# A change to a kernel

A Trainium2 kernel in Tile. Each change is traced through the code before it is run; then its result is given, and at the end why.

## The inputs

From the reference program:

~~~python
kernel_name = 'mk_xattn_ffn_d1_seqx_r2_228e2e'
~~~

The reference program's inputs, by name, type and shape:

~~~text
x: float32 [8, 1024, 1024]
ctx_2048: float32 [8, 64, 1024]
mask_BxS2_bk0: bool [8, 64]
L0_ffn_weight: float32 [1024, 1024]
L0_ffn_lora_A: float32 [8, 16, 1024]
L0_ffn_lora_B: float32 [8, 1024, 16]
L0_ffn_router_w: float32 [8, 1024]
~~~

## The kernel

This version passes the check below.

~~~python
import math
from contextlib import ExitStack
import concourse.bass as bass
import concourse.tile as tile
from concourse import mybir
from concourse.bass import ts
from concourse.masks import make_identity
from concourse._compat import with_exitstack
F32 = mybir.dt.float32
U32 = mybir.dt.uint32
U8 = mybir.dt.uint8
AF = mybir.ActivationFunctionType
ALU = mybir.AluOpType
AX = mybir.AxisListType
P = 128
EPS = 1e-5
NEG = 1e30
SCALING = 2.0
@with_exitstack
def kernel_body(
    ctx: ExitStack,
    tc: tile.TileContext,
    x: bass.AP,
    mem: bass.AP,
    mask: bass.AP,
    w_t: bass.AP,
    ar_t: bass.AP,
    lb: bass.AP,
    out: bass.AP,
):
    nc = tc.nc
    B, S, D = x.shape
    M = mem.shape[1]
    O = w_t.shape[1]
    ER = lb.shape[0]
    E = ar_t.shape[1] - ER
    R = ER // E
    KD = D // P
    HB = 512
    NH = O // HB
    NT = B * S // P
    TPB = S // P
    QD = D // 4
    NB = 32
    xf = x.rearrange("b s d -> (b s) d")
    of = out.rearrange("b s d -> (b s) d")
    memf = mem.rearrange("b m d -> (b m) d")
    NP = NT // 2
    NQ = NP // 2
    PPB = TPB // 2
    KH = KD // 2
    HK = KH // 2
    HH = HB // 2
    const = ctx.enter_context(tc.tile_pool(name="const", bufs=1))
    xpool = ctx.enter_context(tc.tile_pool(name="xpool", bufs=10))
    ring = ctx.enter_context(tc.tile_pool(name="ring", bufs=6))
    turned = ctx.enter_context(tc.tile_pool(name="turned", bufs=2))
    sums = ctx.enter_context(tc.tile_pool(name="sums", bufs=1))
    memp = ctx.enter_context(tc.tile_pool(name="memp", bufs=2))
    small = ctx.enter_context(tc.tile_pool(name="small", bufs=1))
    dram = ctx.enter_context(tc.tile_pool(name="dram", bufs=3, space=bass.MemoryType.DRAM))
    ps_at = ctx.enter_context(tc.tile_pool(name="ps_at", bufs=1, space=bass.MemoryType.PSUM))
    ps_rt = ctx.enter_context(tc.tile_pool(name="ps_rt", bufs=1, space=bass.MemoryType.PSUM))
    ps_pp = ctx.enter_context(tc.tile_pool(name="ps_pp", bufs=6, space=bass.MemoryType.PSUM))
    mm, tt = nc.tensor.matmul, nc.vector.tensor_tensor
    def bank_of(name: str):
        return ps_pp.tile([P, HB], F32, tag="pp", name=name)
    def load_blocked(dst, rows):
        v = rows.rearrange("(t i) d -> i t d", i=NB)
        for q in range(4):
            nc.sync.dma_start(
                out=dst[q * NB : (q + 1) * NB], in_=v[:, :, q * QD : (q + 1) * QD]
            )
    def transpose_blocked(dst, src):
        nc.vector.transpose(
            dst.rearrange("p k (t i) -> p t k i", i=NB),
            src.rearrange("p t (k i) -> p t k i", i=NB),
        )
    xts, xss, mems = {}, {}, {}
    def load_xs(u: int):
        xss[u] = []
        for r in range(2):
            xs = ring.tile([P, 4, QD], F32, tag="ring", name=f"xs_{u}_{r}")
            load_blocked(xs, xf[(2 * u + r) * P : (2 * u + r + 1) * P, :])
            xss[u].append(xs)
    def load_xt(u: int):
        xts[u] = []
        for r in range(2):
            xt = xpool.tile([P, D], F32, tag="xt", name=f"xt_{u}_{r}")
            nc.sync.dma_start(out=xt, in_=xf[(2 * u + r) * P : (2 * u + r + 1) * P, :])
            xts[u].append(xt)
    def load_mem(b: int, halves=(0, 1)):
        if b not in mems:
            mems[b] = memp.tile([2 * M, D], F32, tag="mem", name=f"mem_{b}")
        for h in halves:
            nc.sync.dma_start(out=mems[b][h * M : (h + 1) * M, :], in_=mem[b])
    art_sb = const.tile([P, KD, ER + E], F32, name="art_sb")
    art_v = ar_t.rearrange("(q k i) c -> q i k c", q=4, i=NB)
    wt_v = w_t.rearrange("(q k i) o -> q i k o", q=4, i=NB)
    blk = {}
    def load_w(kh: int, oh: int):
        w = const.tile([P, KH, HB], F32, name=f"w{kh + 1}{oh + 1}")
        for q in range(4):
            nc.sync.dma_start(
                out=w[q * NB : (q + 1) * NB, :, :],
                in_=wt_v[q][:, kh * KH : (kh + 1) * KH, ts(oh, HB)],
            )
        blk[kh + 1, oh + 1] = w
    load_xt(0)
    load_mem(0, (0,))
    mask_u8 = const.tile([P, B, M], U8, name="mask_u8")
    nc.sync.dma_start(
        out=mask_u8.rearrange("p b m -> p (b m)"),
        in_=mask.rearrange("b m -> (b m)").partition_broadcast(P),
    )
    load_mem(0, (1,))
    for q in range(4):
        nc.sync.dma_start(out=art_sb[q * NB : (q + 1) * NB, :, :], in_=art_v[q])
    load_xt(1)
    load_w(0, 0)
    load_w(1, 1)
    load_w(0, 1)
    lb_sb = const.tile([ER, O], F32, name="lb_sb")
    nc.sync.dma_start(out=lb_sb, in_=lb)
    load_w(1, 0)
    load_xs(2)
    load_xt(2)
    ident = const.tile([P, P], F32, name="ident")
    make_identity(nc, ident)
    eps_sb = const.tile([P, 2], F32, name="eps_sb")
    nc.gpsimd.memset(eps_sb[:, 0:1], EPS)
    nc.gpsimd.memset(eps_sb[:, 1:2], EPS * D)
    iota_e = const.tile([P, 2, E], F32, name="iota_e")
    for e in range(E):
        nc.gpsimd.memset(iota_e[:, :, e : e + 1], float(e))
    biases, valids = {}, {}
    def mask_bias(b: int):
        biases[b] = memp.tile([P, M], F32, tag="bias", name=f"bias_{b}")
        nc.vector.tensor_copy(biases[b], mask_u8[:, b, :])
        valids[b] = memp.tile([P, 1], F32, tag="valid", name=f"valid_{b}")
        nc.vector.tensor_reduce(valids[b], biases[b], AX.X, ALU.max)
        nc.vector.tensor_scalar(biases[b], biases[b], NEG, -NEG, ALU.mult, ALU.add)
    def keep_warm(count: int, src):
        idle = bank_of("idle")
        n = src.shape[-1]
        for _ in range(count):
            mm(idle[:, :n], ident, src, start=True, stop=True)
    def row_stats(mv, src, name: str, parts: int = P):
        st = small.tile([P, D // HB, 6], F32, tag="st", name=f"st_{name}")
        for c in range(D // HB):
            nc.vector.bn_stats(st[:parts, c, :], src[:, ts(c, HB)])
        nc.vector.bn_aggr(mv, st[:parts])
    sts, stds = {}, {}
    def x_sums(u: int):
        sm = small.tile([P, 2, 1], F32, tag="sm", name=f"sm_{u}")
        nm = small.tile([P, 2, 1], F32, tag="nm", name=f"nm_{u}")
        for r in range(2):
            nc.scalar.activation(
                nowhere, xts[u][r], AF.Identity, accum_out=sm[:, r, :]
            )
        nc.scalar.mul(nm, sm, -1.0 / D)
        stds[u] = nm
    def x_squares(u: int):
        ss = small.tile([P, 2, 1], F32, tag="ss", name=f"ss_{u}")
        for r in range(2):
            nc.scalar.activation(
                nowhere, xts[u][r], AF.Square, bias=stds[u][:, r, :],
                accum_out=ss[:, r, :],
            )
        stds[u] = ss
    def x_root(u: int):
        ss = stds[u]
        stds[u] = small.tile([P, 2, 1], F32, tag="std_att", name=f"std_att{u}")
        nc.scalar.activation(stds[u], ss, AF.Sqrt, bias=eps_sb[:, 1:2])
    def x_stats(u: int):
        x_sums(u)
        x_squares(u)
        x_root(u)
    xmv = {}
    def x_stats_vector(u: int, r: int):
        if r == 0:
            xmv[u] = small.tile([P, 2, 2], F32, tag="mv_att", name=f"mv_att{u}", bufs=2)
        row_stats(xmv[u][:, r, :], xts[u][r], f"att{u}_{r}")
    def x_std(u: int):
        mv = xmv.pop(u)
        stds[u] = small.tile([P, 2, 1], F32, tag="std_att", name=f"std_att{u}")
        nc.scalar.activation(
            stds[u], mv[:, :, 1:2], AF.Sqrt, bias=eps_sb[:, 1:2], scale=float(D)
        )
    junk = const.tile([P, D], mybir.dt.bfloat16, name="junk")
    nowhere = junk
    fts = {}
    def f_sums(u: int):
        sm = small.tile([P, 2, 1], F32, tag="smf", name=f"smf_{u}")
        nm = small.tile([P, 2, 1], F32, tag="nmf", name=f"nmf_{u}")
        for r in range(2):
            nc.scalar.activation(
                nowhere, xts[u][r], AF.Identity, accum_out=sm[:, r, :]
            )
        nc.scalar.mul(nm, sm, -1.0 / D)
        fts[u] = nm
    def f_squares(u: int):
        nm = fts[u]
        ss = small.tile([P, 2, 1], F32, tag="ssf", name=f"ssf_{u}")
        for r in range(2):
            nc.scalar.activation(
                nowhere, xts[u][r], AF.Square, bias=nm[:, r, :], accum_out=ss[:, r, :]
            )
        fts[u] = nm, ss
    def f_std(u: int):
        nm, ss = fts[u]
        std = small.tile([P, 2, 1], F32, tag="stdf", name=f"stdf_{u}")
        nc.scalar.activation(std, ss, AF.Sqrt, bias=eps_sb[:, 0:1], scale=1.0 / D)
        fts[u] = nm, std
    def f_rows(u: int):
        nm, std = fts.pop(u)
        rstd = small.tile([P, 2, 1], F32, tag="rstdf", name=f"rstdf_{u}")
        nc.vector.reciprocal(rstd, std)
        nmr = small.tile([P, 2, 1], F32, tag="nmrf", name=f"nmrf_{u}")
        tt(nmr, nm, rstd, ALU.mult)
        for r in range(2):
            h = ring.tile([P, D], F32, tag="ring", name=f"h_{u}_{r}")
            hss.setdefault(u, []).append(h)
            nc.scalar.activation(
                h, xts[u][r], AF.Identity, bias=nmr[:, r, :], scale=rstd[:, r, :]
            )
        norm_send(u)
    def blocked(src):
        return src.rearrange("p (q k i) -> p k q i", q=4, i=NB)
    mcs, mem_ts = {}, {}
    def centre_mem(b: int, chunks: bool):
        m = mems[b]
        if (b, "mv") not in mcs:
            mv = small.tile([P, 2], F32, tag="mv_mem", name=f"mv_mem_{b}", bufs=2)
            row_stats(mv[:M], m[:M], f"mem_{b}", M)
            mcs[b, "mv"] = mv
        mc = ring.tile([P, D], F32, tag="ring", name=f"memc_{b}_{chunks}")
        nc.vector.tensor_scalar(
            mc[:M].rearrange("p (k q i) -> p k q i", q=4, i=NB) if chunks else mc[:M],
            blocked(m[:M]) if chunks else m[:M],
            mcs[b, "mv"][:M, 0:1],
            None,
            ALU.subtract,
        )
        return mc
    def void_mem(b: int):
        nc.scalar.activation(mems[b], mems[b], AF.Identity, scale=valids[b])
    def turn_mem_pe(b: int, chunks: bool):
        mc = centre_mem(b, chunks)
        mt = memp.tile([P, KD, M], F32, tag="memT", name=f"memT_{b}_{chunks}", bufs=1)
        tr = ps_at.tile([P, KD, M], F32, tag="at", name=f"trm_{b}_{chunks}")
        for k in range(KD):
            nc.tensor.transpose(tr[:, k, :], mc[:M, ts(k, P)], ident[:M, :M])
        nc.scalar.copy(mt, tr)
        mem_ts[b, chunks] = mt
    def send_mem(b: int):
        mc = centre_mem(b, False)
        mcs[b] = dram.tile([M, D], F32, tag="md", name=f"md_{b}", bufs=2)
        nc.sync.dma_start(out=mcs[b], in_=mc[:M])
        void_mem(b)
        msr = ring.tile([P, D], F32, tag="ring", name=f"ms_{b}")
        ms = msr[:, : M // NB * QD].rearrange("p (t c) -> p t c", c=QD)
        load_blocked(ms, mcs[b])
        mcs[b, "ms"] = ms
    def turn_mem(b: int):
        mt = memp.tile([P, KD, M], F32, tag="memT", name=f"memT_{b}_True", bufs=1)
        transpose_blocked(mt, mcs[b, "ms"])
        mem_ts[b, True] = mt
    x_ts, scs, ps, pts, ros, hds, hss = {}, {}, {}, {}, {}, {}, {}
    def transpose_pe(parts, src, name: str):
        for c in range(2):
            v = bank_of(f"tr_{name}_{c}").rearrange("p (k i) -> p k i", i=P)
            for k in range(KH):
                nc.tensor.transpose(v[:, k, :], src[:, ts(c * KH + k, P)], ident)
            nc.scalar.copy(parts[c], v)
    def xT_tile(u: int, r: int):
        t = ring.tile([P, KD, P], F32, tag="ring", name=f"xT_{u}_{r}")
        x_ts.setdefault(u, []).append(t)
        return t
    def att_turn_pe(u: int, r: int):
        t = xT_tile(u, r)
        transpose_pe((t[:, :KH, :], t[:, KH:, :]), xts[u][r], f"x{u}_{r}")
    def att_turn(u: int):
        for r in range(2):
            transpose_blocked(xT_tile(u, r), xss[u][r])
    def att_scores(u: int):
        mt = mem_ts[u // PPB, u > 1]
        sct = ps_at.tile([2 * M, P], F32, tag="at", name=f"sct_{u}")
        for k in range(KD):
            for r in range(2):
                mm(
                    sct[r * M : (r + 1) * M, :], mt[:, k, :], x_ts[u][r][:, k, :],
                    start=(k == 0), stop=(k == KD - 1),
                )
        scs[u] = small.tile([2 * M, P], F32, tag="tp", name=f"scts_{u}", bufs=2)
        nc.scalar.copy(scs[u], sct)
    def att_rstd(u: int):
        sts[u] = small.tile([P, 2, 1], F32, tag="rstd_att", name=f"rstd_att{u}")
        nc.vector.reciprocal(sts[u], stds.pop(u))
    def att_sc(u: int):
        sc = ps_at.tile([P, 2, M], F32, tag="at", name=f"sc_{u}")
        nc.tensor.transpose(sc.rearrange("p j m -> p (j m)"), scs.pop(u), ident)
        scs[u] = sc
    def att_exp(u: int):
        b, rstd, sc = u // PPB, sts.pop(u), scs.pop(u)
        s = small.tile([P, 2, M], F32, tag="s", name=f"s_{u}")
        for r in range(2):
            nc.vector.scalar_tensor_tensor(
                s[:, r, :], sc[:, r, :], rstd[:, r, :], biases[b], ALU.mult, ALU.add
            )
        mx = small.tile([P, 2], F32, tag="mx", name=f"mx_{u}")
        nc.vector.tensor_reduce(mx, s, AX.X, ALU.max, negate=True)
        den = small.tile([P, 2], F32, tag="den", name=f"den_{u}")
        for r in range(2):
            nc.scalar.activation(
                s[:, r, :], s[:, r, :], AF.Exp, bias=mx[:, r : r + 1],
                accum_out=den[:, r : r + 1],
            )
        ps[u] = s, den
    def att_divide(u: int):
        s, den = ps[u]
        rden = small.tile([P, 2], F32, tag="rden", name=f"rden_{u}")
        nc.vector.reciprocal(rden, den)
        tt(s, s, rden.unsqueeze(2).to_broadcast([P, 2, M]), ALU.mult)
        ps[u] = s
    def att_turn_p(u: int):
        ptp = ps_at.tile([2 * M, P], F32, tag="at", name=f"ptp_{u}")
        nc.tensor.transpose(ptp, ps.pop(u).rearrange("p j m -> p (j m)"), ident)
        pts[u] = small.tile([2 * M, P], F32, tag="tp", name=f"pt_{u}", bufs=2)
        nc.scalar.copy(pts[u], ptp)
    def att_readout(u: int):
        m = mems[u // PPB]
        for c in range(NH):
            for r in range(2):
                ro = bank_of(f"ro_{u}_{c}_{r}")
                rows = slice(r * M, (r + 1) * M)
                mm(ro, pts[u][rows, :], m[rows, ts(c, HB)], start=True, stop=True)
                ros[u, c, r] = ro
    def att_add_tile(u: int, r: int):
        for c in range(NH):
            add(u, ros.pop((u, c, r)), r, c)
    def att_add(u: int):
        for r in range(2):
            att_add_tile(u, r)
    nst = {}
    def norm_stats(u: int, r: int, at_once: bool = True):
        mv = small.tile([P, 2], F32, tag=f"mv_ffn{r}", name=f"mv_ffn{u}_{r}")
        row_stats(mv, xts[u][r], f"ffn{u}_{r}")
        nst[u, r] = mv
        if at_once:
            norm_std(u, r)
    def norm_std(u: int, r: int):
        mv = nst[u, r]
        std = small.tile([P, 1], F32, tag=f"std_ffn{r}", name=f"std_ffn{u}_{r}")
        nc.scalar.activation(std, mv[:, 1:2], AF.Sqrt, bias=eps_sb[:, 0:1])
        nst[u, r] = mv, std
    def norm_rows(u: int, r: int, here: bool):
        mv, std = nst.pop((u, r))
        rstd = small.tile([P, 1], F32, tag=f"rstd_ffn{r}", name=f"rstd_ffn{u}_{r}")
        nc.vector.reciprocal(rstd, std)
        h = ring.tile([P, D], F32, tag="ring", name=f"h_{u}_{r}")
        hss.setdefault(u, []).append(h)
        if here:
            nc.vector.tensor_scalar(
                h.rearrange("p (k q i) -> p k q i", q=4, i=NB), blocked(xts[u][r]),
                mv[:, 0:1], rstd, ALU.subtract, ALU.mult,
            )
            return
        nmr = small.tile([P, 1], F32, tag=f"nmr{r}", name=f"nmr{u}_{r}")
        nc.vector.scalar_tensor_tensor(nmr, mv[:, 0:1], -1.0, rstd, ALU.mult, ALU.mult)
        nc.scalar.activation(h, xts[u][r], AF.Identity, bias=nmr, scale=rstd)
    def norm_send(u: int):
        hds[u] = dram.tile([2 * P, D], F32, tag="hd", name=f"hd_{u}")
        hs_in, hss[u] = hss[u], []
        for r in range(2):
            nc.sync.dma_start(out=hds[u][r * P : (r + 1) * P, :], in_=hs_in[r])
        for r in range(2):
            hs = ring.tile([P, 4, QD], F32, tag="ring", name=f"hs_{u}_{r}")
            load_blocked(hs, hds[u][r * P : (r + 1) * P, :])
            hss[u].append(hs)
    has, hbs, pas, axls, axwts, sms = {}, {}, {}, {}, {}, {}
    def h_tiles(u: int):
        has[u] = turned.tile([P, 2, KH, P], F32, tag="hA", name=f"hA_{u}")
        hbs[u] = turned.tile([P, 2, KH, P], F32, tag="hB", name=f"hB_{u}", bufs=3)
    def rt_turn_pe(u: int, r: int):
        if r == 0:
            h_tiles(u)
        transpose_pe((has[u][:, r], hbs[u][:, r]), hss[u][r], f"h{u}_{r}")
    def rt_turn_tile(u: int, r: int):
        if r == 0:
            h_tiles(u)
        half = KH * NB
        for t, c in ((has[u], 0), (hbs[u], half)):
            transpose_blocked(t[:, r], hss[u][r][:, :, c : c + half])
    def rt_turn(u: int):
        for r in range(2):
            rt_turn_tile(u, r)
    def rt_low_rank(u: int):
        for r in range(2):
            rt_low_rank_tile(u, r)
    def rt_low_rank_tile(u: int, r: int):
        if r == 0:
            pas[u] = ps_rt.tile([P, 2, ER + E], F32, tag="rt", name=f"pa_{u}")
        pa = pas[u]
        for k in range(KD):
            h = (has[u] if k < KH else hbs[u])[:, r, k % KH, :]
            mm(pa[:, r, :], h, art_sb[:, k, :], start=(k == 0), stop=(k == KD - 1))
        if r == 1:
            axls[u] = small.tile([P, 2, ER + E], F32, tag="axl", name=f"axl_{u}", bufs=1)
            nc.scalar.copy(axls[u], pas.pop(u))
    def rt_top(u: int):
        axl = axls[u]
        top = small.tile([P, 2, 8], F32, tag="top", name=f"top_{u}")
        idx = small.tile([P, 2, 8], U32, tag="idx", name=f"idx_{u}")
        for r in range(2):
            nc.vector.max(top[:, r, :], axl[:, r, ER : ER + E])
        dl = small.tile([P, 2, 1], F32, tag="dl", name=f"dl_{u}")
        tt(dl, top[:, :, 1:2], top[:, :, 0:1], ALU.subtract)
        e2 = small.tile([P, 2, 1], F32, tag="e2", name=f"e2_{u}")
        nc.scalar.activation(e2, dl, AF.Exp)
        for r in range(2):
            nc.vector.max_index(idx[:, r, :], top[:, r, :], axl[:, r, ER : ER + E])
        idf = small.tile([P, 2, 2], F32, tag="idf", name=f"idf_{u}")
        nc.vector.tensor_copy(idf, idx[:, :, 0:2])
        we = small.tile([P, 2, E], F32, tag="we", name=f"we_{u}")
        we2 = small.tile([P, 2, E], F32, tag="we2", name=f"we2_{u}")
        for t, i in ((we, 0), (we2, 1)):
            tt(t, iota_e, idf[:, :, i : i + 1].to_broadcast([P, 2, E]), ALU.is_equal)
        w1 = small.tile([P, 2, 1], F32, tag="w1", name=f"w1_{u}")
        nc.vector.tensor_scalar(w1, e2, 1.0, None, ALU.add)
        nc.vector.reciprocal(w1, w1)
        w2 = small.tile([P, 2, 1], F32, tag="w2", name=f"w2_{u}")
        tt(w2, w1, e2, ALU.mult)
        for t, w in ((we, w1), (we2, w2)):
            tt(t, t, w.to_broadcast([P, 2, E]), ALU.mult)
        tt(we, we, we2, ALU.add)
        for r in range(2):
            ax_e = axl[:, r, :ER].rearrange("p (e r) -> p e r", r=R)
            tt(ax_e, ax_e, we[:, r, :].unsqueeze(2).to_broadcast([P, E, R]), ALU.mult)
    def rt_turn_low_rank(u: int):
        axl = axls.pop(u)
        trw = ps_rt.tile([ER, 2, P], F32, tag="rt", name=f"trw_{u}")
        for r in range(2):
            nc.tensor.transpose(trw[:, r, :], axl[:, r, :ER], ident)
        axwts[u] = small.tile([ER, 2, P], F32, tag="axwt", name=f"axwt_{u}", bufs=2)
        nc.scalar.copy(axwts[u], trw)
    def block_sums(outs, a11, a12, a21, a22):
        s1, s2, s3, s4 = outs
        def one():
            tt(s1, a21, a22, ALU.add)
            tt(s2, s1, a11, ALU.subtract)
        def two():
            tt(s4, a12, s2, ALU.subtract)
            tt(s3, a11, a21, ALU.subtract)
        return one, two
    def rt_sums(u: int):
        sms[u] = sums.tile([P, 2, KH, P], F32, tag="s14", name=f"s14_{u}", bufs=2)
        s2, s3 = [
            sums.tile([P, 2, HK, P], F32, tag=f"s{i}", name=f"s{i}_{u}").rearrange(
                "p h k i -> p (h k) i"
            )
            for i in (2, 3)
        ]
        outs = sss[u] = sms[u][:, 0], s2, s3, sms[u][:, 1]
        ha, hb = has[u], hbs[u]
        for do in block_sums(outs, ha[:, 0], hb[:, 0], ha[:, 1], hb[:, 1]):
            do()
    sss = {}
    w11, w21, w22, w12 = blk[1, 1], blk[2, 1], blk[2, 2], blk[1, 2]
    t2, t3, t4 = [const.tile([P, KH, HB], F32, name=f"t{i}") for i in (2, 3, 4)]
    t1 = w12
    def weight_sums(*todo):
        for k in range(KH):
            for o, x1, x2, op in todo:
                tt(o[:, k, :], x1[:, k, :], x2[:, k, :], op)
    quarters = {}
    def quarter(w, i: int, j: int):
        return w[:, i * HK : (i + 1) * HK, j * HH : (j + 1) * HH]
    def quarter_sums(name: str, w):
        b11, b12, b21, b22 = [quarter(w, i, j) for i in (0, 1) for j in (0, 1)]
        q2, q3, q4 = [
            const.tile([P, HK, HH], F32, name=f"{name}_{i}") for i in (2, 3, 4)
        ]
        tt(q3, b22, b12, ALU.subtract)
        tt(q2, q3, b11, ALU.add)
        tt(b12, b12, b11, ALU.subtract)
        tt(q4, b21, q2, ALU.subtract)
        quarters[name] = b11, b21, b22, b12, q2, q3, q4
    def add(u: int, bank, r: int, c: int):
        xc = xts[u][r][:, ts(c, HB)]
        tt(xc, bank, xc, ALU.add)
    def lora(u: int, bank, r: int, c0: int, n: int):
        mm(bank, axwts[u][:, r, :], lb_sb[:, c0 : c0 + n], start=False, stop=True,
           skip_group_check=True)
    def block(bank, a, w, start: bool, between=None, after: int = 0):
        n = a.shape[1]
        if between and not isinstance(between, dict):
            between = {after: between}
        for k in range(n):
            mm(bank, a[:, k, :], w[:, k, :], start=(start and k == 0), stop=(k == n - 1),
               skip_group_check=True)
            if between and k in between:
                between[k]()
    pps = {}
    def product(u: int, i: int, between=None, after: int = 0):
        if i == 1:
            pps[u] = bank_of(f"b5_{u}") if u < 2 else None, bank_of(f"ch_{u}")
        b5, chain = pps[u]
        if i == 1:
            block(chain, has[u][:, 0], w11, True, between, after)
        elif i == 5:
            block(b5, sms[u][:, 0], t1, True, between, after)
        elif i == 6:
            block(chain, sss[u][1], t2, False, between, after)
        elif i == 7:
            block(chain, sss[u][2], t3, False, between, after)
        else:
            lora(u, chain, 1, HB, HB)
    def product_add(u: int, i: int):
        b5, chain = pps[u]
        if i == 5:
            add(u, b5, 1, 1)
            add(u, b5, 0, 1)
        else:
            add(u, chain, *{1: (0, 0), 6: (0, 1), 7: (1, 0), 8: (1, 1)}[i])
    L2 = {2: (0, 0), 3: (0, 1), 4: (1, 0), 5: (None, 1)}
    def joint_plain(i: int, p: int, between=None, after: int = 0):
        r, c = L2[i]
        bank = bank_of(f"j{i}_{p}")
        a, w = {
            2: (hbs[p][:, 0], w21), 3: (sms[p][:, 1], w22), 4: (hbs[p][:, 1], t4)
        }[i]
        block(bank, a, w, True, between, after)
        lora(p, bank, r, c * HB, HB)
        return lambda: add(p, bank, r, c)
    jss = {}
    def joint_sums(i: int, u: int):
        tags = "s2", "s3", "q3", "q4"
        outs = [
            sums.tile([P, 2, HK, P], F32, tag=t, name=f"{t}_j{i}_{u}") for t in tags
        ]
        of_pair = sms if i == 5 else hbs
        up, lo = of_pair[u], of_pair[u + 1]
        for r, j in ((0, 5), (1, 3)) if i == 5 else ((0, 2), (1, 4)):
            jss[j] = [o[:, r] for o in outs]
        return block_sums(
            outs, up[:, :, :HK], up[:, :, HK:], lo[:, :, :HK], lo[:, :, HK:]
        )
    def joint(i: int, u: int, hooks):
        v = u + 1
        r, c = L2[i]
        a, d = [
            {2: hbs[p][:, 0], 3: sms[p][:, 1], 4: hbs[p][:, 1], 5: sms[p][:, 0]}[i]
            for p in (u, v)
        ]
        s1, s2, s3, s4 = jss.pop(i)
        name = {2: "w21", 3: "w22", 4: "t4", 5: "t1"}[i]
        b11, b21, b22, q1, q2, q3, q4 = quarters[name]
        lower, upper = bank_of(f"jl{i}_{u}"), bank_of(f"ju{i}_{u}")
        p2, p5, p4, chain = [b[:, k * HH : (k + 1) * HH] for b in (upper, lower) for k in (0, 1)]
        def to_x(p, src, first: int, n: int):
            cols = slice(c * HB + first, c * HB + first + n)
            for row in (0, 1) if r is None else (r,):
                xc = xts[p][row][:, cols]
                tt(xc, src, xc, ALU.add)
        def part(p, k: int, src):
            to_x(p, src, k * HH, HH)
        def low(p, bank, k: int):
            if r is not None:
                lora(p, bank, r, c * HB + k * HH, HH)
        def hook(step: int):
            for do in hooks.get(step, ()):
                do()
        block(p4, d[:, HK:], q4, True)
        low(v, p4, 0)
        hook(1)
        block(chain, a[:, :HK], b11, True)
        part(u, 0, chain)
        hook(2)
        block(p2, a[:, HK:], b21, True)
        low(u, p2, 0)
        hook(3)
        block(p5, s1, q1, True)
        part(v, 1, p5)
        hook(4)
        block(chain, s2, q2, False)
        part(u, 1, chain)
        hook(5)
        block(p5, s4, b22, False)
        low(u, p5, 1)
        hook(6)
        block(chain, s3, q3, False)
        part(v, 0, chain)
        to_x(u, upper, 0, HB)
        hook(7)
        def end():
            low(v, chain, 1)
            to_x(v, lower, 0, HB)
        return end
    def store(u: int, r: int, cols=slice(0, D)):
        nc.sync.dma_start(
            out=of[(2 * u + r) * P : (2 * u + r + 1) * P, cols], in_=xts[u][r][:, cols]
        )
    def start():
        keep_warm(8, ident)
        for r in range(2):
            x_stats_vector(0, r)
            att_turn_pe(0, r)
        keep_warm(5, ident)
        turn_mem_pe(0, False)
        mask_bias(0)
        x_std(0)
        void_mem(0)
        keep_warm(2, ident)
        att_rstd(0)
        att_scores(0)
        att_sc(0)
        att_exp(0)
        x_stats_vector(1, 0)
        att_turn_pe(1, 0)
        att_divide(0)
        att_turn_p(0)
        att_readout(0)
        x_stats_vector(1, 1)
        x_std(1)
        att_turn_pe(1, 1)
        att_add_tile(0, 0)
        norm_stats(0, 0)
        att_add_tile(0, 1)
        norm_rows(0, 0, True)
        norm_stats(0, 1)
        att_scores(1)
        keep_warm(2, w11[:, 0, :])
        rt_turn_pe(0, 0)
        norm_rows(0, 1, True)
        att_rstd(1)
        att_sc(1)
        att_exp(1)
        product(0, 1)
        rt_turn_pe(0, 1)
        att_divide(1)
        att_turn_p(1)
        rt_low_rank(0)
        nc.scalar.mul(lb_sb, lb_sb, SCALING)
        product_add(0, 1)
        rt_sums(0)
        att_readout(1)
        weight_sums((t3, w22, w12, ALU.subtract), (t2, t3, w11, ALU.add))
        product(0, 6)
        rt_top(0)
        product_add(0, 6)
        rt_turn_low_rank(0)
        weight_sums((t1, w12, w11, ALU.subtract))
        product(0, 7)
        att_add_tile(1, 0)
        product_add(0, 7)
        norm_stats(1, 0)
        att_add_tile(1, 1)
        norm_rows(1, 0, True)
        norm_stats(1, 1)
        product(0, 5)
        product(0, 8)
        product_add(0, 5)
        norm_rows(1, 1, True)
        rt_turn_pe(1, 0)
        turn_mem_pe(0, True)
        product(1, 1)
        product_add(0, 8)
        rt_turn_pe(1, 1)
        x_stats(2)
        att_turn(2)
        product_add(1, 1)
        rt_low_rank(1)
        rt_sums(1)
        att_scores(2)
        load_xs(3)
        load_xt(3)
        load_mem(1)
        product(1, 6, lambda: att_sc(2))
        att_rstd(2)
        att_exp(2)
        att_turn(3)
        rt_top(1)
        product_add(1, 6)
        att_divide(2)
        product(1, 5, lambda: att_turn_p(2), 2)
        rt_turn_low_rank(1)
        weight_sums((t4, w21, t2, ALU.subtract))
        product_add(1, 5)
        product(1, 7)
        product_add(1, 7)
        att_readout(2)
        product(1, 8)
        att_add(2)
        product_add(1, 8)
    def norm(u: int):
        for r in range(2):
            norm_rows(u, r, False)
        norm_send(u)
    def first_joint():
        end = joint_plain(3, 0)
        x_stats(3)
        for r in range(2):
            norm_stats(2, r)
        norm(2)
        end()
        att_scores(3)
        end = joint_plain(3, 1, lambda: att_sc(3))
        att_rstd(3)
        att_exp(3)
        end()
        att_divide(3)
        load_xs(4)
        load_xt(4)
        end = joint_plain(2, 0, lambda: att_turn_p(3), 1)
        mask_bias(1)
        send_mem(1)
        end()
        att_readout(3)
        end = joint_plain(2, 1)
        att_add(3)
        rt_turn(2)
        end()
        for r in range(2):
            norm_stats(3, r)
        norm(3)
        store(0, 0)
        store(1, 0)
        load_xt(5)
        x_stats(4)
        quarter_sums("w22", w22)
        end = joint_plain(4, 0)
        turn_mem(1)
        att_turn(4)
        load_xs(5)
        end()
        rt_sums(2)
        end = joint_plain(4, 1)
        quarter_sums("t1", t1)
        att_scores(4)
        def last():
            end()
            for p in (0, 1):
                store(p, 1)
            att_rstd(4)
            att_exp(4)
        pending.append(last)
    pending = []
    def quad(u: int):
        v, n, m, f = [u + i for i in range(1, 5)]
        more = n < NP
        far = f < NP
        b = f // PPB
        new_mem = far and f % PPB == 0
        product(u, 1, (lambda: att_sc(n)) if u == 2 else None, 1)
        pending.pop()()
        product_add(u, 1)
        if new_mem:
            load_mem(b)
        if more:
            x_stats(m)
        rt_low_rank_tile(u, 0)
        rt_turn(v)
        product(u, 6)
        if more:
            att_turn(m)
        if u == 2:
            att_divide(n)
            att_turn_p(n)
        product_add(u, 6)
        if far:
            load_xs(f)
            load_xt(f)
        rt_low_rank_tile(u, 1)
        product(u, 7)
        rt_top(u)
        if new_mem:
            mask_bias(b)
            send_mem(b)
        product_add(u, 7)
        if more:
            att_readout(n)
            att_scores(m)
            rt_turn_low_rank(u)
            att_add(n)
        if more:
            product(v, 1, {0: lambda: att_sc(m), 2: lambda: product(u, 8)})
            att_rstd(m)
            att_exp(m)
            rt_sums(v)
            product_add(u, 8)
            product_add(v, 1)
            f_sums(n)
            att_divide(m)
            rt_low_rank_tile(v, 0)
            product(v, 6, lambda: att_turn_p(m), 1)
            f_squares(n)
        else:
            rt_sums(v)
            product(v, 1, {0: lambda: rt_turn_low_rank(u), 2: lambda: product(u, 8)})
            product_add(u, 8)
            product_add(v, 1)
            rt_low_rank_tile(v, 0)
            product(v, 6)
        if far:
            att_turn(f)
        product_add(v, 6)
        rt_low_rank_tile(v, 1)
        product(v, 7)
        if new_mem:
            turn_mem(b)
        rt_top(v)
        if more:
            f_std(n)
            f_rows(n)
        product_add(v, 7)
        one, two = joint_sums(5, u)
        one()
        if more:
            att_readout(m)
        if far:
            att_scores(f)
        if u == 2:
            quarter_sums("w21", w21)
        if more:
            rt_turn_low_rank(v)
            att_add(m)
        two()
        def low_v():
            product(v, 8)
            product_add(v, 8)
        if more:
            hooks = {2: [low_v]}
        else:
            hooks = {1: [lambda: rt_turn_low_rank(v)], 3: [low_v]}
        if far:
            x_sums(f)
            x_squares(f)
            x_root(f)
            hooks[3] = [lambda: att_sc(f)]
        end_5 = joint(5, u, hooks)
        hooks = {1: [end_5]}
        if more:
            f_sums(m)
            hooks[5] = [lambda: rt_turn(n)]
        if far:
            hooks[2] = [lambda: att_rstd(f), lambda: att_exp(f)]
            hooks[7] = [lambda: att_divide(f)]
        end_3 = joint(3, u, hooks)
        if m + 2 < NP:
            load_xs(m + 2)
        one, two = joint_sums(2, u)
        one()
        hooks = {1: [end_3], 2: [two]}
        if more:
            f_squares(m)
            f_std(m)
            hooks[5] = [lambda: f_rows(m)]
        if far:
            hooks[3] = [lambda: att_turn_p(f)]
        if u == 2:
            hooks[7] = [lambda: quarter_sums("t4", t4)]
        end_2 = joint(2, u, hooks)
        def rows_0():
            end_2()
            for p in (u, v):
                store(p, 0)
            if m + 2 < NP:
                load_xt(m + 2)
        hooks = {1: [rows_0]}
        if more:
            hooks[5] = [lambda: rt_sums(n)]
        end_4 = joint(4, u, hooks)
        def last():
            end_4()
            for p in (u, v):
                store(p, 1)
        pending.append(last)
    engines = mybir.EngineType
    with tc.manual_schedule(engines={engines.PE, engines.DVE, engines.Activation, engines.SP}):
        start()
        first_joint()
        for q in range(1, NQ):
            quad(2 * q)
        pending.pop()()
_OUT_SHAPE = (8, 1024, 1024)
def kernel(**inputs):
    import numpy as _np
    import concourse.bacc as _bacc
    import concourse.tile as _tile
    from concourse import mybir as _mybir
    from concourse.bass_utils import run_bass_kernel_spmd as _run
    lora_a = _np.asarray(inputs["L0_ffn_lora_A"])
    lora_b = _np.asarray(inputs["L0_ffn_lora_B"])
    n_e, n_r, d_in = lora_a.shape
    router = _np.asarray(inputs["L0_ffn_router_w"])
    laid_out = {
        "x": _np.asarray(inputs["x"]),
        "ctx": _np.asarray(inputs["ctx_2048"]),
        "mask": _np.asarray(inputs["mask_BxS2_bk0"]),
        "w_t": _np.asarray(inputs["L0_ffn_weight"]).T,
        "ar_t": _np.concatenate([lora_a.reshape(n_e * n_r, d_in), router], axis=0).T,
        "lb": lora_b.transpose(0, 2, 1).reshape(n_e * n_r, lora_b.shape[1]),
    }
    nc = _bacc.Bacc("TRN2", target_bir_lowering=False, num_devices=1)
    arrays, args = {}, []
    for name, a in laid_out.items():
        a = _np.ascontiguousarray(a)
        arrays[f"in_{name}_dram"] = a
        args.append(
            nc.dram_tensor(
                f"in_{name}_dram", a.shape, _mybir.dt.from_np(a.dtype), kind="ExternalInput"
            ).ap()
        )
    args.append(
        nc.dram_tensor("out_0_dram", _OUT_SHAPE, _mybir.dt.float32, kind="ExternalOutput").ap()
    )
    with _tile.TileContext(nc) as tc:
        kernel_body(tc, *args)
    r = _run(nc, [arrays], core_ids=[0])
    return r.results[0]["out_0_dram"]
~~~

## The check

Each version is built for the chip and then run in the instruction-level simulator with its race detector on. The run must end, and the outputs must be finite and agree with the reference within bounds. A version can fail by a data race, a semaphore race, a deadlock, NaN or inf, wrong values, a read of memory that it has not written, or a refusal by the build. The simulator fills memory that was never written with NaN and refuses most reads of bytes that still belong to an earlier tile. Tile gives a tile its slot at its first write; tiles of one tag take their slots in the order in which the code first writes them, while other ready work may be reordered; a deadlock over slots is found when the kernel is built.

## Change 1, to the kernel above

~~~diff
--- before.py
+++ after.py
@@ -114,17 +114,20 @@
         in_=mask.rearrange("b m -> (b m)").partition_broadcast(P),
     )
     load_mem(0, (1,))
+    load_xt(1)
+    load_w(0, 0)
+    load_w(1, 0)
     for q in range(4):
         nc.sync.dma_start(out=art_sb[q * NB : (q + 1) * NB, :, :], in_=art_v[q])
-    load_xt(1)
-    load_w(0, 0)
+    load_xs(2)
+    load_xt(2)
+    load_w(0, 1)
     load_w(1, 1)
-    load_w(0, 1)
     lb_sb = const.tile([ER, O], F32, name="lb_sb")
     nc.sync.dma_start(out=lb_sb, in_=lb)
-    load_w(1, 0)
-    load_xs(2)
-    load_xt(2)
+    load_xs(3)
+    load_xt(3)
+    load_mem(1)
     ident = const.tile([P, P], F32, name="ident")
     make_identity(nc, ident)
     eps_sb = const.tile([P, 2], F32, name="eps_sb")
@@ -267,19 +270,23 @@
         transpose_blocked(mt, mcs[b, "ms"])
         mem_ts[b, True] = mt
     x_ts, scs, ps, pts, ros, hds, hss = {}, {}, {}, {}, {}, {}, {}
-    def transpose_pe(parts, src, name: str):
+    def transpose_pe(parts, src, name: str, later: bool = False):
+        copies = []
         for c in range(2):
             v = bank_of(f"tr_{name}_{c}").rearrange("p (k i) -> p k i", i=P)
             for k in range(KH):
                 nc.tensor.transpose(v[:, k, :], src[:, ts(c * KH + k, P)], ident)
-            nc.scalar.copy(parts[c], v)
+            copies.append(lambda c=c, v=v: nc.scalar.copy(parts[c], v))
+            if not later:
+                copies.pop()()
+        return copies
     def xT_tile(u: int, r: int):
         t = ring.tile([P, KD, P], F32, tag="ring", name=f"xT_{u}_{r}")
         x_ts.setdefault(u, []).append(t)
         return t
-    def att_turn_pe(u: int, r: int):
+    def att_turn_pe(u: int, r: int, later: bool = False):
         t = xT_tile(u, r)
-        transpose_pe((t[:, :KH, :], t[:, KH:, :]), xts[u][r], f"x{u}_{r}")
+        return transpose_pe((t[:, :KH, :], t[:, KH:, :]), xts[u][r], f"x{u}_{r}", later)
     def att_turn(u: int):
         for r in range(2):
             transpose_blocked(xT_tile(u, r), xss[u][r])
@@ -601,7 +608,23 @@
         nc.sync.dma_start(
             out=of[(2 * u + r) * P : (2 * u + r + 1) * P, cols], in_=xts[u][r][:, cols]
         )
-    def start():
+    def x_std_tile(u: int, r: int):
+        if r == 0:
+            stds[u] = small.tile([P, 2, 1], F32, tag="std_att", name=f"std_att{u}")
+        nc.scalar.activation(
+            stds[u][:, r, :], xmv[u][:, r, 1:2], AF.Sqrt, bias=eps_sb[:, 1:2],
+            scale=float(D),
+        )
+    def add_and_stats(u: int, r: int):
+        st = small.tile([P, D // HB, 6], F32, tag="st", name=f"st_ffn{u}_{r}")
+        for c in range(NH):
+            add(u, ros.pop((u, c, r)), r, c)
+            nc.vector.bn_stats(st[:, c, :], xts[u][r][:, ts(c, HB)])
+        mv = small.tile([P, 2], F32, tag=f"mv_ffn{r}", name=f"mv_ffn{u}_{r}")
+        nc.vector.bn_aggr(mv, st)
+        nst[u, r] = mv
+        norm_std(u, r)
+    def first():
         keep_warm(8, ident)
         for r in range(2):
             x_stats_vector(0, r)
@@ -609,139 +632,149 @@
         keep_warm(5, ident)
         turn_mem_pe(0, False)
         mask_bias(0)
+        nc.vector.tensor_scalar(mems[0], mems[0], valids[0], None, ALU.mult)
         x_std(0)
-        void_mem(0)
         keep_warm(2, ident)
         att_rstd(0)
         att_scores(0)
         att_sc(0)
         att_exp(0)
-        x_stats_vector(1, 0)
-        att_turn_pe(1, 0)
+        copies = att_turn_pe(1, 0, True)
+        keep_warm(5, ident)
         att_divide(0)
         att_turn_p(0)
         att_readout(0)
+        x_stats_vector(1, 0)
+        x_std_tile(1, 0)
+        for do in copies:
+            do()
+        att_turn_pe(1, 1)
+        add_and_stats(0, 0)
+        keep_warm(10, ident)
+        add(0, ros.pop((0, 0, 1)), 1, 0)
+        norm_rows(0, 0, True)
+        rt_turn_pe(0, 0)
+        add(0, ros.pop((0, 1, 1)), 1, 1)
+        norm_stats(0, 1)
+        norm_rows(0, 1, True)
         x_stats_vector(1, 1)
-        x_std(1)
-        att_turn_pe(1, 1)
-        att_add_tile(0, 0)
-        norm_stats(0, 0)
-        att_add_tile(0, 1)
-        norm_rows(0, 0, True)
-        norm_stats(0, 1)
+        x_std_tile(1, 1)
+        banks = {}
+        def plain(r: int, c: int, k: int, between=None):
+            if k == 0:
+                banks[r, c] = bank_of(f"plain_{r}_{c}")
+            block(
+                banks[r, c], (has, hbs)[k][0][:, r], blk[k + 1, c + 1], k == 0, between
+            )
+        def finish(r: int, c: int):
+            lora(0, banks[r, c], r, c * HB, HB)
+        def plain_add(r: int, c: int):
+            add(0, banks[r, c], r, c)
+        plain(0, 0, 0)
         att_scores(1)
-        keep_warm(2, w11[:, 0, :])
-        rt_turn_pe(0, 0)
-        norm_rows(0, 1, True)
+        rt_turn_pe(0, 1)
         att_rstd(1)
-        att_sc(1)
+        plain(0, 0, 1, {0: lambda: att_sc(1)})
         att_exp(1)
-        product(0, 1)
-        rt_turn_pe(0, 1)
+        att_turn(2)
         att_divide(1)
+        rt_low_rank_tile(0, 0)
         att_turn_p(1)
-        rt_low_rank(0)
         nc.scalar.mul(lb_sb, lb_sb, SCALING)
-        product_add(0, 1)
-        rt_sums(0)
+        x_sums(2)
+        rt_low_rank_tile(0, 1)
+        turn_mem_pe(0, True)
+        plain(1, 0, 0)
+        rt_top(0)
+        x_squares(2)
+        x_root(2)
         att_readout(1)
-        weight_sums((t3, w22, w12, ALU.subtract), (t2, t3, w11, ALU.add))
-        product(0, 6)
-        rt_top(0)
-        product_add(0, 6)
+        plain(1, 0, 1)
+        att_add(1)
+        for r in range(2):
+            norm_stats(1, r)
+            norm_rows(1, r, True)
+        att_scores(2)
         rt_turn_low_rank(0)
-        weight_sums((t1, w12, w11, ALU.subtract))
-        product(0, 7)
-        att_add_tile(1, 0)
-        product_add(0, 7)
-        norm_stats(1, 0)
-        att_add_tile(1, 1)
-        norm_rows(1, 0, True)
-        norm_stats(1, 1)
-        product(0, 5)
-        product(0, 8)
-        product_add(0, 5)
-        norm_rows(1, 1, True)
-        rt_turn_pe(1, 0)
-        turn_mem_pe(0, True)
-        product(1, 1)
-        product_add(0, 8)
-        rt_turn_pe(1, 1)
-        x_stats(2)
-        att_turn(2)
-        product_add(1, 1)
-        rt_low_rank(1)
-        rt_sums(1)
-        att_scores(2)
-        load_xs(3)
-        load_xt(3)
-        load_mem(1)
-        product(1, 6, lambda: att_sc(2))
+        def finish_left():
+            finish(0, 0)
+            finish(1, 0)
+        plain(0, 1, 0, {1: lambda: att_sc(2), 3: finish_left})
         att_rstd(2)
         att_exp(2)
+        for r in range(2):
+            plain_add(r, 0)
+        plain(0, 1, 1)
+        att_divide(2)
+        weight_sums((t3, w22, w12, ALU.subtract), (t2, t3, w11, ALU.add))
+        for r in range(2):
+            rt_turn_pe(1, r)
+        finish(0, 1)
+        plain_add(0, 1)
+        x_stats(3)
+        store(0, 0)
+        plain(1, 1, 0, {1: lambda: att_turn_p(2)})
+        rt_sums(1)
+        att_readout(2)
+        plain(1, 1, 1)
+        att_add(2)
         att_turn(3)
+        finish(1, 1)
+        weight_sums((t1, w12, w11, ALU.subtract))
+        plain_add(1, 1)
+        store(0, 1)
+        f_sums(2)
+        f_squares(2)
+        f_std(2)
+        load_xs(4)
+        load_xt(4)
+        product(1, 1)
+        product_add(1, 1)
+        f_rows(2)
+        att_scores(3)
+        rt_low_rank_tile(1, 0)
+        att_sc(3)
+        att_rstd(3)
+        att_exp(3)
+        rt_low_rank_tile(1, 1)
+        product(1, 6)
+        att_divide(3)
+        product_add(1, 6)
         rt_top(1)
-        product_add(1, 6)
-        att_divide(2)
-        product(1, 5, lambda: att_turn_p(2), 2)
-        rt_turn_low_rank(1)
+        product(1, 5, lambda: att_turn_p(3), 1)
+        product_add(1, 5)
         weight_sums((t4, w21, t2, ALU.subtract))
-        product_add(1, 5)
+        mask_bias(1)
+        send_mem(1)
         product(1, 7)
         product_add(1, 7)
-        att_readout(2)
-        product(1, 8)
-        att_add(2)
+        x_stats(4)
+        att_readout(3)
+        rt_turn_low_rank(1)
+        load_xt(5)
+        att_turn(4)
+        att_add(3)
+        end = joint_plain(3, 1, {0: lambda: product(1, 8)})
         product_add(1, 8)
-    def norm(u: int):
-        for r in range(2):
-            norm_rows(u, r, False)
-        norm_send(u)
-    def first_joint():
-        end = joint_plain(3, 0)
-        x_stats(3)
-        for r in range(2):
-            norm_stats(2, r)
-        norm(2)
+        f_sums(3)
+        f_squares(3)
+        f_std(3)
+        quarter_sums("w22", w22)
         end()
-        att_scores(3)
-        end = joint_plain(3, 1, lambda: att_sc(3))
-        att_rstd(3)
-        att_exp(3)
+        end = joint_plain(2, 1)
+        rt_turn(2)
+        turn_mem(1)
         end()
-        att_divide(3)
-        load_xs(4)
-        load_xt(4)
-        end = joint_plain(2, 0, lambda: att_turn_p(3), 1)
-        mask_bias(1)
-        send_mem(1)
-        end()
-        att_readout(3)
-        end = joint_plain(2, 1)
-        att_add(3)
-        rt_turn(2)
-        end()
-        for r in range(2):
-            norm_stats(3, r)
-        norm(3)
-        store(0, 0)
         store(1, 0)
-        load_xt(5)
-        x_stats(4)
-        quarter_sums("w22", w22)
-        end = joint_plain(4, 0)
-        turn_mem(1)
-        att_turn(4)
-        load_xs(5)
-        end()
+        f_rows(3)
         rt_sums(2)
         end = joint_plain(4, 1)
         quarter_sums("t1", t1)
+        load_xs(5)
         att_scores(4)
         def last():
             end()
-            for p in (0, 1):
-                store(p, 1)
+            store(1, 1)
             att_rstd(4)
             att_exp(4)
         pending.append(last)
@@ -878,8 +911,7 @@
         pending.append(last)
     engines = mybir.EngineType
     with tc.manual_schedule(engines={engines.PE, engines.DVE, engines.Activation, engines.SP}):
-        start()
-        first_joint()
+        first()
         for q in range(1, NQ):
             quad(2 * q)
         pending.pop()()
~~~

### Trace

1. The diff, hunk by hunk.
 - Load section: `load_xt(1)`, `load_w(0, 0)` and `load_w(1, 0)` move ahead of `art_sb`; `load_xs(2)` and `load_xt(2)` move up. `load_xs(3)`, `load_xt(3)` and `load_mem(1)` move here from the middle of `start()`. Tags touched: `ring`, `xt`, `mem`.
 - `transpose_pe` and `att_turn_pe` gain `later`, which hands back the PSUM copies as closures (tag `pp`).
 - New helpers `x_std_tile` and `add_and_stats` (tags `std_att`, `st`, `mv_ffn0/1`, `std_ffn0/1`).
 - `start()` and `first_joint()` become one `first()`. Pair 0 uses the plain product with `blk[k + 1, c + 1]` and banks `plain_r_c`. Voiding of `mems[0]` goes to the vector engine.
 - The bottom call becomes `first()`.

2. Shapes. `_OUT_SHAPE = (8, 1024, 1024)` gives B=8, S=1024, D=1024. So KD=8, KH=4, QD=256, NT=64, NP=32, TPB=8 and PPB=4. The score layout `[2 * M, P]`, turned with a 128 identity, fixes M=64. A ring tile is 4 KiB per partition.

3. `xt` slots: `xpool` has `bufs=10`. The load section now writes xt for pairs 0, 1, 2 and 3, which is 8 tiles. `load_xt(4)` brings that to 10. `load_xt(5)` needs two releases, and `store(0, 0)` and `store(0, 1)` stand before it on the SP queue. Their data come from `plain_add`, also earlier. This count closes.

4. `mem` slots: `memp` has `bufs=2`, with mem_0 and mem_1 both written in the load section. The next is mem_2, from a later `quad`, after the last use of mem_0 in `att_readout(3)`. Two slots hold two tiles, so the early `load_mem(1)` fits.

5. `ring` slots: do the early loads leave room? The pool line is untouched: `tile_pool(name="ring", bufs=6)`. Every ring tile shares `tag="ring"`. First writes in code order are:
 - `load_xs(2)`: xs_2_0 and xs_2_1, 2 slots held.
 - `load_xs(3)`: xs_3_0 and xs_3_1, 4 held.
 - `att_turn_pe(0, 0)` in `first()`: xT_0_0, 5 held.
 - `att_turn_pe(0, 1)`: xT_0_1, 6 held.
 - `turn_mem_pe(0, False)` calls `centre_mem`, which does `mc = ring.tile([P, D], F32, tag="ring", ...)`: memc_0_False, the seventh.

6. Can any of the six be released before the seventh is written? Their last readers, one by one:
 - xs_2_0 and xs_2_1 are read only by `att_turn(2)`, through `transpose_blocked(xT_tile(u, r), xss[u][r])`. That call stands after `att_exp(1)`, on the vector queue far behind the memc write.
 - xs_3_0 and xs_3_1 are read only by `att_turn(3)`, later still, after `att_add(2)`.
 - xT_0_0 and xT_0_1 are read by `att_scores(0)`: `mm(sct[...], mt[:, k, :], x_ts[u][r][:, k, :], ...)`. No other statement reads `x_ts[0]`.
 So the only early release is that of the xT_0 pair, by `att_scores(0)`.

7. Can `att_scores(0)` run without memc? Its stationary operand is `mem_ts[0, False]`, set by `turn_mem_pe(0, False)`. There `nc.tensor.transpose(tr[:, k, :], mc[:M, ts(k, P)], ident[:M, :M])` reads memc into PSUM, and `nc.scalar.copy(mt, tr)` fills memT. The chain is memc write, transposes, copy, `att_scores(0)`, release of xT_0, slot for memc. This is a cycle. Program order points the same way, since `turn_mem_pe` precedes `att_scores(0)` and the body runs under `manual_schedule` for PE, DVE, Activation and SP.

8. Could the xs_3 loads be put off past memc, as loose DMAs outside the manual block? Slots go at first write, and tiles of one tag are first written in code order. `load_xs(3)` is written ahead of `first()`, so xs_3_0 and xs_3_1 precede xT_0_0 in that order. Postponing xs_3 would push xT_0 and memc back behind it. Rotation rather than a free list would not help either: the seventh tile would wait for xs_2_0, held until `att_turn(2)`, which itself stands behind the memc write on the vector queue.

9. Does the count agree with the version before? There only xs_2 was loaded ahead: xs_2 ×2, xT_0 ×2 and memc_0 make 5, and xT_1_0 makes 6. xT_1_1 came after `att_scores(0)` had freed the xT_0 pair. There `load_xs(3)` stood after `att_turn(2)`, whose reads free the xs_2 pair. The move of `load_xs(3)` takes up the two slots that memc and xT_1_0 used.

10. Remaining places, briefly.
 - The voiding `nc.vector.tensor_scalar(mems[0], mems[0], valids[0], None, ALU.mult)` follows `mask_bias(0)`, which writes `valids[0]`; `centre_mem(0, True)` later reads the cached mean, as it also did after the old `void_mem(0)`. A `[P, 1]` scalar is legal on the vector engine by the Trainium skill's VectorE page.
 - `copies.append(lambda c=c, v=v: ...)` binds `c` and `v`; `parts` is the argument of one call. Nothing is rebound late.
 - `finish` issues lora with `start=False` after `plain(r, c, 1)`, and `axwts[0]` is set by `rt_turn_low_rank(0)` before `finish_left` runs as a hook. The names exist in time.
 - `plain(0, 0, ...)` and `plain(1, 0, ...)` use `blk[1, 1]` and `blk[2, 1]` unchanged. The second column reads `blk[1, 2]` and `blk[2, 2]` before `weight_sums((t1, w12, w11, ...))` overwrites w12, because `plain(1, 1, 0)` is traced earlier. Tracked dependencies hold that order.

11. Weighing. The arithmetic of the plain product and the closures shows no fault in what was followed. The ring pool does: six slots are held by xs_2, xs_3 and xT_0, and the seventh tile, memc_0_False, is needed before any of them can be freed. The cycle does not depend on timing and is met at the start of `first()`, before any output exists. The forecast is a slot deadlock, most likely found while the kernel is built.

Verdict before the run: it deadlocks (chance of passing: 3 in 100).

### Result

The version deadlocked.

~~~text
DeadlockException: Deadlock detected!
Tile memc_0_False_236 (needed by I-237, InstTensorScalarPtr from kernel.py::241) is waiting for a slot of tag 'ring' of pool 'ring' (bufs=6); all of that tag's slots are held by xT_0_0_195, xT_0_1_212, xs_2_0_115, xs_2_1_120, xs_3_0_141, xs_3_1_146.
If the tiles on a line above must be live at the same time, raise bufs= for their tag or give some of them another tag.
  line 950, in kernel: with _tile.TileContext(nc) as tc:
~~~

## Trying a fix

Steps 5 to 7 found it: `memc_0_False`, line 241, is the seventh tile of `ring` (bufs=6), behind `xs_2`, `xs_3` and `xT_0`, two each. `load_xs(3)` must follow the reads in `att_turn(2)`; raising bufs by two would cost 8 KiB per partition.

~~~diff
--- before.py
+++ after.py
@@ -126,5 +126,4 @@
     lb_sb = const.tile([ER, O], F32, name="lb_sb")
     nc.sync.dma_start(out=lb_sb, in_=lb)
-    load_xs(3)
     load_xt(3)
     load_mem(1)
@@ -678,4 +677,5 @@
         att_exp(1)
         att_turn(2)
+        load_xs(3)
         att_divide(1)
         rt_low_rank_tile(0, 0)
~~~

Five ring tiles are live at `memc_0_False`. After `att_turn(2)`, `xT_2` and `xs_3` hold four slots and the `h_1` pair fills six; `att_scores(2)` then frees two. The later peak, `xs_4`, `hs_2`, `ms_1` and `xT_4_0`, also reaches six, and `xT_4_1` takes the slot of `xs_4_0`. Six `pp` banks suffice in the recount. SBUF space does not grow. What weighs against it is a race or value fault in the rewritten opening that the deadlock hid. Chance of passing: 82 in 100.

The patched version passed the check.

The run confirms that the moved `load_xs(3)` breaks the cycle, in the build and the simulator only, since the patched version was not run on a chip. It cures the fault and keeps `load_xt(3)` and `load_mem(1)` early. It gives up the early start of the xs_3 loads. "`load_xs(3)` must follow the reads in `att_turn(2)`" is too strong: by the count a place just after `norm_rows(0, 1, True)` would avoid the deadlock too, though it was not run.

## Why change 1 failed

The deciding rule is the check's: a tile takes its slot at its first write, in code order within its tag, and waits until a slot is free. A holder whose last reader depends on the waiting tile, or stands behind its write on an engine kept in program order, cannot free one.

Before the change, `load_xs(3)` stood after `att_turn(2)` in `start()`, so its tiles came after the xs_2 pair had been read, and the opening held only one pair loaded ahead.

On a chip. The build stops while the instructions are being ordered, so no program exists and nothing reaches a chip.

The trace in hindsight. The forecast was right, and steps 5 to 7 decided it.

Step 9 is false in "xT_1_0 makes 6". In the starting kernel `att_scores(0)` comes before `att_turn_pe(1, 0)`, so the xT_0 pair and memc have had their last reads by then; the peak in that stretch is 5. Hence "the two slots that memc and xT_1_0 used" is also wrong: five slots were needed at memc, and the two early xs_3 tiles raise that to seven.

The patched version passed with `load_xt(3)` and `load_mem(1)` still in the load section, which agrees with the counts of steps 3 and 4, and it keeps the lines cleared in step 10.

To carry over. When a tile's first write is moved earlier, count the tiles of its tag that are still held at each later first write. Where they fill the slots, ask whether any holder's last reader can run without the tile that is waiting.
